# A change to a kernel

A Trainium2 kernel in Tile. Each change is traced through the code before it is run; then its result is given, and at the end why.

## The inputs

The reference program's inputs, by name, type and shape:

~~~text
x: float32 [8, 256, 1024]
ctx_4096: float32 [8, 256, 1024]
L0_attn_q_weight: float32 [1024, 1024]
L0_attn_q_scale: float32 [1024]
L0_attn_k_weight: float32 [256, 1024]
L0_attn_k_scale: float32 [256]
L0_attn_v_weight: float32 [256, 1024]
L0_attn_v_scale: float32 [256]
L0_attn_o_weight: float32 [1024, 1024]
L0_attn_o_scale: float32 [1024]
L0_xattn_Wq_d: float32 [1024, 128]
L0_xattn_W_qk: float32 [128, 1024]
L0_xattn_Wkv_d: float32 [1024, 64]
L0_xattn_Wv_u: float32 [64, 1024]
L0_ffn_U1: float32 [1024, 256]
L0_ffn_V1: float32 [256, 5504]
L0_ffn_U2: float32 [2752, 256]
L0_ffn_V2: float32 [256, 1024]
L0_ffn_b1: float32 [5504]
L0_ffn_b2: float32 [1024]
~~~

## The kernel

This version passes the check below.

~~~python
from contextlib import ExitStack
import numpy as np
import concourse.bass as bass
import concourse.tile as tile
from concourse import mybir
from concourse.masks import make_identity
from concourse._compat import with_exitstack
F32 = mybir.dt.float32
F32R = mybir.dt.float32r
U8 = mybir.dt.uint8
AF = mybir.ActivationFunctionType
ALU = mybir.AluOpType
AX = mybir.AxisListType
PSUM = bass.MemoryType.PSUM
P = 128
FMAX = float(np.finfo(np.float32).max)
@with_exitstack
def decoder_layer(
    ctx: ExitStack,
    tc: tile.TileContext,
    x: bass.AP,
    cx: bass.AP,
    qw: bass.AP,
    qs: bass.AP,
    kw: bass.AP,
    ks: bass.AP,
    vw: bass.AP,
    vs: bass.AP,
    ow: bass.AP,
    os_: bass.AP,
    wqd: bass.AP,
    wqk: bass.AP,
    wkvd: bass.AP,
    wvu: bass.AP,
    u1: bass.AP,
    v1: bass.AP,
    u2: bass.AP,
    v2: bass.AP,
    b1: bass.AP,
    b2: bass.AP,
    out: bass.AP,
):
    nc = tc.nc
    B, S, E = x.shape
    NT = B * S // P
    TB = S // P
    EC = E // P
    H, KVH, HD = 32, 8, 32
    KVD = KVH * HD
    XH, XD = 16, 64
    R = u1.shape[1]
    RC = R // P
    INTER = u2.shape[0]
    NF = (INTER + P - 1) // P
    FULL = INTER // P
    LAST = INTER - FULL * P
    xf = x.rearrange("b (t p) e -> (b t) p e", p=P)
    cf = cx.rearrange("b (t p) e -> (b t) p e", p=P)
    of = out.rearrange("b (t p) e -> (b t) p e", p=P)
    const = ctx.enter_context(tc.tile_pool(name="const", bufs=1, side="left"))
    stat = ctx.enter_context(tc.tile_pool(name="stat", bufs=1, side="left"))
    small = ctx.enter_context(tc.tile_pool(name="small", bufs=4, side="left"))
    dram = ctx.enter_context(tc.tile_pool(name="dram", bufs=1, space=bass.MemoryType.DRAM))
    wt = ctx.enter_context(tc.tile_pool(name="weights", bufs=1, side="right"))
    psA = ctx.enter_context(tc.tile_pool(name="psA", bufs=2, space=PSUM))
    psB = ctx.enter_context(tc.tile_pool(name="psB", bufs=1, space=PSUM))
    pss = ctx.enter_context(tc.tile_pool(name="pss", bufs=4, space=PSUM))
    pso = ctx.enter_context(tc.tile_pool(name="pso", bufs=1, space=PSUM))
    xin = ctx.enter_context(tc.tile_pool(name="x_in", bufs=4, side="left"))
    wk_ = ctx.enter_context(tc.tile_pool(name="work", bufs=1, side="left"))
    ident = const.tile([P, P], F32, name="ident")
    make_identity(nc, ident)
    ones = const.tile([P, P], F32, name="ones")
    nc.gpsimd.memset(ones, 1.0)
    mhalf = const.tile([P, TB], F32, name="mhalf")
    nc.gpsimd.memset(mhalf, -0.5)
    x1 = dram.tile([NT, P, E], F32, name="x1")
    x2 = dram.tile([NT, P, E], F32, name="x2")
    dve, act = nc.vector.tensor_copy, nc.scalar.copy
    turn = [0]
    def bank(shape, name):
        turn[0] += 1
        if turn[0] % 3 == 1:
            return psB.tile(shape, F32, tag="psB", name=name)
        return psA.tile(shape, F32, tag="psA", name=name)
    def moments(mv, j, xs):
        st = small.tile([P, 2, 6], F32, tag="st", name="st")
        for h in range(2):
            nc.vector.bn_stats(st[:, h, :], xs[:, h * 512 : (h + 1) * 512])
        nc.vector.bn_aggr(mv[:, j, :], st.rearrange("p a b -> p (a b)"))
    def inv_std(rs, mv):
        nc.gpsimd.tensor_scalar_add(rs, mv[:, :, 1], 1e-5)
        nc.gpsimd.tensor_tensor(rs, rs, mhalf[:, : rs.shape[1]], ALU.pow)
    idle, credit = [], [0.0]
    def need(st):
        while not st.ready:
            idle.pop(0)()
    def statistics(st, mv, rs, tiles, first=False):
        st.ready = False
        def piece(j, h):
            if h == 0:
                st.six = small.tile([P, 2, 6], F32, tag="st", name="st")
            nc.vector.bn_stats(st.six[:, h, :], tiles[j][:, h * 512 : (h + 1) * 512])
            if h == 1:
                nc.vector.bn_aggr(mv[:, j, :], st.six.rearrange("p a b -> p (a b)"))
                if j == TB - 1:
                    inv_std(rs, mv)
                    st.ready = True
        pieces = [lambda j=j, h=h: piece(j, h) for j in range(TB) for h in range(2)]
        idle[:] = pieces + idle if first else idle + pieces
    mv2 = [stat.tile([P, TB, 2], F32, name=f"mv2_{b}") for b in range(B)]
    rs2 = [stat.tile([P, TB], F32, name=f"rs2_{b}") for b in range(B)]
    mv3 = [stat.tile([P, TB, 2], F32, name=f"mv3_{b}") for b in range(B)]
    rs3 = [stat.tile([P, TB], F32, name=f"rs3_{b}") for b in range(B)]
    def normed_half(x_, mv, rs, h):
        xn = wk_.tile([P, 512], F32, tag="xn", name="xn", bufs=2)
        nc.vector.tensor_scalar(
            xn, x_[:, h * 512 : (h + 1) * 512], mv, rs, ALU.subtract, ALU.mult
        )
        return xn
    def four_T(src, name):
        ps = bank([P, 4, P], name)
        for k in range(4):
            nc.tensor.transpose(ps[:, k, :], src[:, k * P : (k + 1) * P], ident)
        return ps
    class State:
        pass
    later, ripe = [], []
    def settle():
        now = list(ripe)
        ripe[:] = later
        later.clear()
        for f in now:
            f()
    class Part:
        def __init__(self, us, main, ahead=None):
            self.us, self.main, self.todo = us, main, ahead
        def ahead(self):
            if self.todo is not None:
                self.todo()
                self.todo = None
    queue = []
    def run_part():
        settle()
        p = queue.pop(0)
        p.ahead()
        if queue:
            queue[0].ahead()
        p.main()
        credit[0] += p.us
        while idle and credit[0] > 1.7:
            credit[0] -= 1.7
            idle.pop(0)()
        if not idle:
            credit[0] = 0.0
    qT_w = [wt.tile([P, EC, P], F32R, tag=f"qw{c}", name=f"qT_w{c}") for c in range(EC)]
    kT_w = wt.tile([P, EC, KVD], F32R, tag="kw", name="kT_w")
    vT_w = wt.tile([P, EC, KVD], F32R, tag="vw", name="vT_w")
    oT_w = wt.tile([P, EC, E], F32R, tag="ow", name="oT_w")
    v_sc = wt.tile([P, KVD], F32, tag="v_sc", name="v_sc")
    o_sc = wt.tile([P, E], F32, tag="o_sc", name="o_sc")
    def load_x(b):
        out = []
        for t in range(TB):
            xs = xin.tile([P, E], F32, tag="xin", name="xs")
            nc.sync.dma_start(xs, xf[b * TB + t])
            out.append(xs)
        return out
    xb, xr = {}, {}
    prow = wk_.tile([20, P], F32, tag="z", name="prow", bufs=2)
    for gh in range(2):
        nc.sync.dma_start(
            prow[gh * 4 : (gh + 1) * 4, :].rearrange("r (j d) -> r j d", d=HD),
            qs[gh * 512 : (gh + 1) * 512].rearrange("(j r d) -> r j d", j=4, r=4),
        )
    nc.sync.dma_start(prow[8:10, :], ks.rearrange("(c p) -> c p", p=P))
    nc.sync.dma_start(prow[10:12, :], vs.rearrange("(c p) -> c p", p=P))
    nc.sync.dma_start(prow[12:20, :], os_.rearrange("(c p) -> c p", p=P))
    pcol = wt.tile([P, 20], F32, name="pcol")
    ps = bank([P, 20], "ps_p")
    nc.tensor.transpose(ps, prow, ident[:20, :20])
    nc.vector.tensor_copy(pcol, ps)
    scol = wt.tile([P, 20], F32, name="scol")
    blocks = []
    def block(put, t, col, w, q=False, o=False):
        a = State()
        a.put, a.t, a.col, a.rows, a.q, a.o = put, t, col, w, q, o
        blocks.append(a)
    def columns(dst, t):
        return lambda e0: dst[:, e0 : e0 + 4, t * P : (t + 1) * P]
    for t in range(2):
        block(columns(kT_w, t), t, 8 + t, kw)
    for c in range(2):
        block(columns(qT_w[c], 0), c, c, qw, q=True)
    for t in range(2):
        block(columns(vT_w, t), t, 10 + t, vw)
    for c in range(2, EC):
        block(columns(qT_w[c], 0), c, c, qw, q=True)
    for t in range(EC):
        block(columns(oT_w, t), t, 12 + t, ow, o=True)
    room = ["oh1a", "oh1b", "ol1a", "ol1b", "oh0b", "ol0b", "oh0a", "ol0a"]
    where = room + room[:6] + room[:4] + room[:2]
    after = {}
    for i in range(len(room), len(where)):
        last = max(k for k in range(i) if where[k] == where[i])
        after.setdefault(last, []).append(i)
    def weight_load(i):
        a = blocks[i]
        a.w = wk_.tile([P, E], F32, tag=where[i], name="w")
        if a.q:
            gh, r = a.t // 4, a.t % 4
            for j in range(4):
                r0 = ((gh * 4 + j) * 4 + r) * HD
                nc.sync.dma_start(a.w[j * HD : (j + 1) * HD, :], a.rows[r0 : r0 + HD, :])
        elif a.o:
            rows = a.rows[a.t * P : (a.t + 1) * P, :]
            for c in range(EC):
                nc.sync.dma_start(
                    a.w[:, c * P : (c + 1) * P].rearrange("p (j d) -> p j d", d=HD),
                    rows.rearrange("p (g j r d) -> p g r j d", g=2, j=4, r=4)[:, c // 4, c % 4],
                )
        else:
            nc.sync.dma_start(a.w, a.rows[a.t * P : (a.t + 1) * P, :])
    def weight_sum(i):
        a = blocks[i]
        total = small.tile([P, 1], F32, tag="rs", name="total")
        nc.vector.tensor_reduce(total, a.w, AX.X, ALU.add, apply_absolute_value=True)
        s = small.tile([P, 1], F32, tag="s", name="s")
        nc.vector.tensor_scalar(s, total, 1.0 / E, 1e-8, ALU.mult, ALU.max)
        nc.gpsimd.tensor_scalar_mul(total, total, 0.0)
        nc.gpsimd.tensor_add(s, s, total)
        nc.gpsimd.tensor_mul(scol[:, a.col : a.col + 1], s, pcol[:, a.col : a.col + 1])
    def weight_turn(i):
        a = blocks[i]
        for h in range(2):
            nc.scalar.activation(
                a.put(4 * h), four_T(a.w[:, h * 512 : (h + 1) * 512], "ps_w"), AF.Sign
            )
    def weight_next(i):
        weight_turn(i)
        weight_sum(i)
        for k in after.get(i, []):
            weight_load(k)
    def scale_part(col0, n, dst):
        box = {}
        def ahead():
            box["dg"] = wk_.tile([P, n, P], F32, tag="xn", name="dg", bufs=2)
            for k in range(n):
                nc.gpsimd.tensor_scalar_mul(
                    box["dg"][:, k, :], ident, scol[:, col0 + k : col0 + k + 1]
                )
        def main():
            ps = bank([P, n, P], "ps_d")
            for k in range(n):
                nc.tensor.matmul(ps[:, k, :], ones, box["dg"][:, k, :], start=True, stop=True)
            nc.vector.tensor_copy(dst, ps.rearrange("p k c -> p (k c)"))
        return Part(0.3 * n, main, ahead)
    def weight(i):
        return Part(1.1, lambda: weight_next(i))
    def split(hi, lo, src):
        nc.scalar.copy(hi, src)
        nc.vector.tensor_sub(lo, src, hi)
    def nan_to_num(dst, y, shape, then):
        fin = wk_.tile(shape, U8, tag="fin", name="fin", bufs=2)
        tmp = wk_.tile(shape, F32, tag="z", name="tmp", bufs=2)
        nc.vector.tensor_scalar(dst, y, 0.0, 1e6, ALU.max, ALU.min)
        nc.gpsimd.tensor_scalar(tmp, y, 0.0, -1e6, ALU.min, ALU.max)
        nc.gpsimd.tensor_add(dst, dst, tmp)
        nc.vector.tensor_scalar(fin, y, 0.0, 0.0, ALU.mult, ALU.is_equal)
        def finish():
            nc.vector.copy_predicated(dst, fin, y)
            if then is not None:
                then()
        later.append(finish)
    def ln_parts(st, b):
        def ahead(q):
            t, h = q // 2, q % 2
            need(st)
            st.xn = getattr(st, "xn", {})
            st.xn[q] = normed_half(xb[b][t], st.mv[:, t, 0:1], st.rs[:, t : t + 1], h)
        def main(q):
            t, h = q // 2, q % 2
            if q == 0:
                st.xh = wk_.tile([P, EC, S], F32R, tag="xh", name="xh")
                st.xl = wk_.tile([P, EC, S], F32R, tag="xl", name="xl")
            ps = four_T(st.xn.pop(q), "ps_t")
            e4, t4 = slice(h * 4, (h + 1) * 4), slice(t * P, (t + 1) * P)
            split(st.xh[:, e4, t4], st.xl[:, e4, t4], ps)
        return [Part(0.5, lambda q=q: main(q), lambda q=q: ahead(q)) for q in range(2 * TB)]
    def ln_moments(st, b):
        st.mv = small.tile([P, TB, 2], F32, tag="mv1", name="mv1")
        st.rs = small.tile([P, TB], F32, tag="rs1", name="rs1")
        statistics(st, st.mv, st.rs, xb[b], first=True)
    def proj_T(st, w, col0, dst, then=None):
        box = {}
        def main(i):
            if i == 0:
                box["ps"] = bank([P, 2, S], "ps_q")
                box["y"] = wk_.tile([P, 2, S], F32, tag="y", name="y", bufs=2)
            ps, y = box["ps"], box["y"]
            for e in range(EC):
                for x_ in (st.xh, st.xl):
                    nc.tensor.matmul(
                        ps[:, i, :],
                        w(i, e),
                        x_[:, e, :],
                        start=(e == 0 and x_ is st.xh),
                        stop=(e == EC - 1 and x_ is st.xl),
                    )
            if i == 1:
                for k in range(2):
                    nc.scalar.activation(
                        y[:, k, :], ps[:, k, :], AF.Copy,
                        scale=scol[:, col0 + k : col0 + k + 1],
                    )
                nan_to_num(dst(), y, [P, 2, S], then)
        return [Part(2.0, lambda i=i: main(i)) for i in range(2)]
    def first_chunk(st, w, col, dst, scale=None):
        ps = bank([P, S], "ps_q1")
        for e in range(EC):
            for x_ in (st.xh, st.xl):
                nc.tensor.matmul(
                    ps, w(e), x_[:, e, :],
                    start=(e == 0 and x_ is st.xh),
                    stop=(e == EC - 1 and x_ is st.xl),
                )
        y = wk_.tile([P, S], F32, tag="y", name="y1", bufs=2)
        nc.scalar.activation(y, ps, AF.Copy, scale=scol[:, col : col + 1])
        fin = wk_.tile([P, S], U8, tag="fin", name="fin", bufs=2)
        tmp = wk_.tile([P, S], F32, tag="z", name="tmp", bufs=2)
        nc.vector.tensor_scalar(dst, y, 0.0, 1e6, ALU.max, ALU.min)
        nc.vector.tensor_scalar(tmp, y, 0.0, -1e6, ALU.min, ALU.max)
        nc.vector.tensor_scalar(fin, y, 0.0, 0.0, ALU.mult, ALU.is_equal)
        nc.vector.tensor_add(dst, dst, tmp)
        nc.vector.copy_predicated(dst, fin, y)
        if scale is not None:
            nc.vector.tensor_scalar_mul(dst, dst, scale)
    def q_parts(st, c0):
        return proj_T(
            st, lambda i, e: qT_w[c0 + i][:, e, :], c0, lambda: st.qT[:, c0 : c0 + 2, :]
        )
    K_SCALE = float(1.0 / np.sqrt(np.float32(HD)))
    def k_parts(st):
        def dst():
            st.kT = wk_.tile([P, 2, S], F32, tag="kT", name="kT", bufs=2)
            st.qT = wk_.tile([P, EC, S], F32, tag="qT", name="qT", bufs=2)
            return st.kT
        def then():
            nc.vector.tensor_scalar_mul(st.kT, st.kT, K_SCALE)
        return proj_T(st, lambda i, e: kT_w[:, e, i * P : (i + 1) * P], 8, dst, then)
    def v_parts(st):
        box = {}
        def main(t):
            if t == 0:
                box["ps"] = bank([P, TB, KVD], "ps_v")
                box["y"] = wk_.tile([P, TB, KVD], F32, tag="y", name="y", bufs=2)
            ps, y = box["ps"], box["y"]
            for e in range(EC):
                for x_ in (st.xh, st.xl):
                    nc.tensor.matmul(
                        ps[:, t, :],
                        x_[:, e, t * P : (t + 1) * P],
                        vT_w[:, e, :],
                        start=(e == 0 and x_ is st.xh),
                        stop=(e == EC - 1 and x_ is st.xl),
                    )
            if t == TB - 1:
                for k in range(TB):
                    nc.vector.tensor_mul(y[:, k, :], ps[:, k, :], v_sc)
                st.v = wk_.tile([P, TB, KVD], F32, tag="v", name="v", bufs=2)
                nan_to_num(st.v, y, [P, TB, KVD], None)
        return [Part(2.0, lambda t=t: main(t)) for t in range(TB)]
    def o_parts(st, t, h):
        b = st.b
        g = b * TB + t
        box = {}
        def main(half):
            if half == 0:
                box["ps"] = bank([P, 512], "ps_o")
            ps = box["ps"]
            for c in range(half * EC // 2, (half + 1) * EC // 2):
                for o_ in (st.oh, st.ol):
                    nc.tensor.matmul(
                        ps,
                        o_[c // 4][:, c % 4, t * P : (t + 1) * P],
                        oT_w[:, c, h * 512 : (h + 1) * 512],
                        start=(c == 0 and o_ is st.oh),
                        stop=(c == EC - 1 and o_ is st.ol),
                    )
            if half:
                y = wk_.tile([P, 512], F32, tag="y", name="y", bufs=2)
                nc.vector.tensor_mul(y, ps, o_sc[:, h * 512 : (h + 1) * 512])
                z = wk_.tile([P, 512], F32, tag="z", name="z", bufs=2)
                def then():
                    xs = xr[b][t][:, h * 512 : (h + 1) * 512]
                    nc.gpsimd.tensor_add(xs, xs, z)
                    if h == 1:
                        later.append(leave)
                def leave():
                    nc.gpsimd.dma_start(x1[g], xr[b][t])
                    if t == TB - 1:
                        statistics(xts[b], mv2[b], rs2[b], xr[b])
                nan_to_num(z, y, [P, 512], then)
        return [Part(2.0, lambda i=i: main(i)) for i in range(2)]
    def turned(p):
        ps = bank([P, TB, S], "ps_pt")
        for k in range(TB):
            for t in range(TB):
                nc.tensor.transpose(
                    ps[:, k, t * P : (t + 1) * P], p[:, t, k * P : (k + 1) * P], ident
                )
        pT = wk_.tile([P, TB, S], F32, tag="pT", name="pT", bufs=4)
        nc.scalar.copy(pT, ps)
        return pT
    class Self:
        def __init__(self, st, c):
            self.st, self.c = st, c
        def scores(self):
            st, c = self.st, self.c
            s = [pss.tile([P, TB, S], F32, tag="pss", name="s") for _ in range(4)]
            for t in range(TB):
                for j in range(4):
                    p0 = 32 * j
                    nc.tensor.matmul(
                        s[j][:, t, :],
                        st.qT[p0 : p0 + 32, c, t * P : (t + 1) * P],
                        st.kT[p0 : p0 + 32, c // 4, :],
                        start=True,
                        stop=True,
                    )
            return s
        def sums(self):
            self.po = pso.tile([P, 2, S], F32, tag="pso", name="po")
            for t in range(TB):
                nc.tensor.transpose(
                    self.po[:4, 1, t * P : (t + 1) * P], self.sm[:, t, :], ident
                )
            self.rT = wk_.tile([4, S], F32, tag="rT", name="rT")
            nc.vector.tensor_copy(self.rT, self.po[:4, 1, :])
        def spread(self):
            self.rb = wk_.tile([P, S], F32, tag="rb", name="rb")
            nc.scalar.dma_start(
                self.rb,
                self.rT.unsqueeze(1).to_broadcast([4, HD, S]),
            )
        def weighted(self, pTs):
            for k in range(TB):
                for j in range(4):
                    g, p0 = 4 * (self.c // 4) + j, 32 * j
                    nc.tensor.matmul(
                        self.po[p0 : p0 + 32, 0, :],
                        self.st.v[:, k, g * HD : (g + 1) * HD],
                        pTs[j][:, k, :],
                        start=(k == 0),
                        stop=(k == TB - 1),
                    )
        def early(self):
            pass
        def late(self):
            st, c = self.st, self.c
            if c == 0:
                i = st.b % 2
                st.oh, st.ol = [
                    [wk_.tile([P, 4, S], F32R, tag=f"{n}{i}{h}", name=n) for h in "ab"]
                    for n in ("oh", "ol")
                ]
            nc.vector.tensor_mul(self.rb, self.po[:, 0, :], self.rb)
            split(st.oh[c // 4][:, c % 4, :], st.ol[c // 4][:, c % 4, :], self.rb)
    class Cross:
        def __init__(self, st, c):
            self.st, self.c = st, c
        def scores(self):
            st, c = self.st, self.c
            s = [pss.tile([P, TB, S], F32, tag="pss", name="s") for _ in range(4)]
            for i in range(2):
                for t in range(TB):
                    for j in range(2):
                        p0 = XD * j
                        nc.tensor.matmul(
                            s[2 * i + j][:, t, :],
                            st.cqk[p0 : p0 + XD, 2 * c + i, t * P : (t + 1) * P],
                            st.ckv[p0 : p0 + XD, :],
                            start=True,
                            stop=True,
                        )
            return s
        def sums(self):
            pass
        def spread(self):
            pass
        def weighted(self, pTs):
            self.po = pso.tile([P, 2, S], F32, tag="pso", name="po")
            for i in range(2):
                for k in range(TB):
                    for j in range(2):
                        nc.tensor.matmul(
                            self.po[XD * j : XD * (j + 1), i, :],
                            self.st.ckvT[:, k, :],
                            pTs[2 * i + j][:, k, :],
                            start=(k == 0),
                            stop=(k == TB - 1),
                        )
        def early(self):
            self.ol = wk_.tile([P, 2, S], F32, tag=("oh0a", "oh0b")[self.c % 2], name="ol")
            nc.vector.tensor_copy(self.ol, self.po)
        def late(self):
            ps = bank([P, TB, 4 * XD], "ps_o")
            for t in range(TB):
                for i in range(2):
                    nc.tensor.matmul(
                        ps[:, t, i * P : (i + 1) * P],
                        self.ol[:, i, t * P : (t + 1) * P],
                        xw.wvu[:, 2 * self.c + i, :],
                        start=True,
                        stop=True,
                    )
            y = wk_.tile([P, TB, 4 * XD], F32, tag="y", name="y", bufs=2)
            nc.vector.tensor_mul(
                y.rearrange("p t (h d) -> p (t h) d", h=4),
                ps.rearrange("p t (h d) -> p (t h) d", h=4),
                self.sm.rearrange("p t h -> p (t h)").unsqueeze(2).to_broadcast([P, 4 * TB, XD]),
            )
            for t in range(TB):
                xs = self.st.x[t][:, self.c * 4 * XD : (self.c + 1) * 4 * XD]
                nc.gpsimd.tensor_add(xs, xs, y[:, t, :])
    def step(cur, prev, parts, extra=None):
        s = cur.scores()
        nm = small.tile([P, 4, TB], F32, tag="nm", name="nm")
        cur.sm = small.tile([P, TB, 4], F32, tag="sm", name="sm")
        due = prev.prev if prev is not None else None
        if due is not None:
            due.early()
        pTs = []
        for j in range(4):
            nc.vector.tensor_reduce(nm[:, j, :], s[j], AX.X, ALU.max, negate=True)
            if prev is not None:
                pTs.append(turned(prev.p[j]))
        for p in queue[: min(parts, 2)]:
            p.ahead()
        if due is not None:
            due.late()
        cur.p, cur.prev = [], prev
        exps = []
        def exp(j, t):
            if t == 0:
                cur.p.append(wk_.tile([P, TB, S], F32, tag="p", name="p", bufs=4))
            nc.scalar.activation(
                cur.p[j][:, t, :], s[j][:, t, :], AF.Exp,
                bias=nm[:, j, t : t + 1], accum_out=cur.sm[:, t, j : j + 1],
            )
        exps = [(j, t) for j in range(4) for t in range(TB)]
        pe, sc = 0.0, 1.0
        for k in range(parts):
            pe += queue[0].us
            while exps and sc < pe:
                exp(*exps.pop(0))
                sc += 0.49
            if k and k == parts - 1 and prev is not None:
                prev.spread()
            run_part()
            if k == 0 and prev is not None:
                prev.sums()
            if k == 0 and extra is not None:
                extra()
        for e in exps:
            exp(*e)
        if parts < 2 and prev is not None:
            if not parts:
                prev.sums()
            prev.spread()
        if not parts and extra is not None:
            extra()
        nc.vector.reciprocal(cur.sm, cur.sm)
        if prev is not None:
            prev.weighted(pTs)
            prev.prev = None
        return cur
    xw = State()
    xs_of = {}
    def cross_weights():
        w = wt.tile([P, 2, E], F32, tag="kw", name="w_down")
        xw.wqd = w[:, 0, :].rearrange("p (e l) -> p e l", e=EC)
        xw.wkvd = w[:, 1, :].rearrange("p (e a l) -> p e a l", e=EC, a=2)
        w = wt.tile([P, 2, E], F32, tag="vw", name="w_up")
        xw.wqk = w[:, 0, :]
        xw.wvu = w[:, 1, :].rearrange("p (i c) -> p i c", i=EC)
        nc.gpsimd.memset(w[:, 1, :], 0.0)
        nc.sync.dma_start(xw.wqd, wqd.rearrange("(e p) l -> p e l", p=P))
        nc.sync.dma_start(xw.wqk, wqk)
        for i in range(2):
            nc.sync.dma_start(xw.wkvd[:, :, i, :], wkvd.rearrange("(e p) l -> p e l", p=P))
        for j in range(2):
            nc.sync.dma_start(
                xw.wvu[XD * j : XD * (j + 1), :, XD * j : XD * (j + 1)],
                wvu.rearrange("l (i j d) -> l i j d", j=2, d=XD)[:, :, j, :],
            )
    def cross_x(st):
        st.x = []
        if st.b >= 3:
            need(fbs[(st.b - 3) // 2].half[(st.b - 3) % 2])
        for t in range(TB):
            xs = wt.tile([P, E], F32, tag=f"qw{2 * (st.b % 3) + t}", name="x1t")
            nc.sync.dma_start(xs, x1[st.b * TB + t])
            st.x.append(xs)
    def cross_c(st):
        st.c = []
        for t in range(TB):
            c = wt.tile([P, E], F32, tag=f"qw{6 + t}", name="c")
            nc.sync.dma_start(c, cf[st.b * TB + t])
            st.c.append(c)
    def ctx_parts(st, copies):
        def main(q):
            t, h = q // 2, q % 2
            if q == 0:
                st.cT = wk_.tile([P, EC, S], F32, tag="xh", name="cT")
            ps = four_T(st.c[t][:, h * 512 : (h + 1) * 512], "ps_c")
            copies[h](st.cT[:, h * 4 : (h + 1) * 4, t * P : (t + 1) * P], ps)
        return [Part(0.5, lambda q=q: main(q)) for q in range(2 * TB)]
    def ckv_part(st):
        def main():
            ps = bank([P, S], "ps_k")
            for e in range(EC):
                nc.tensor.matmul(
                    ps,
                    xw.wkvd[:, e].rearrange("p a l -> p (a l)"),
                    st.cT[:, e, :],
                    start=(e == 0),
                    stop=(e == EC - 1),
                )
            both = wk_.tile([P, 2, S], F32, tag="kT", name="ckv", bufs=2)
            st.ckv = both[:, 0, :]
            st.ckvT = both[:, 1, 0:P].rearrange("p (k l) -> p k l", k=TB)
            nc.vector.tensor_copy(st.ckv, ps)
        return [Part(3.5, main)]
    def ckvT_part(st):
        def main():
            ps = bank([P, TB, XD], "ps_kt")
            for k in range(TB):
                nc.tensor.transpose(
                    ps[:, k, :], st.ckv[0:XD, k * P : (k + 1) * P], ident[0:XD, 0:XD]
                )
            nc.vector.tensor_copy(st.ckvT, ps)
        return [Part(0.3, main)]
    def lnx_parts(st):
        def ahead(q):
            t, h = q // 2, q % 2
            need(st)
            st.xn = getattr(st, "xn", {})
            st.xn[q] = normed_half(st.x[t], mv2[st.b][:, t, 0:1], rs2[st.b][:, t : t + 1], h)
        def main(q):
            t, h = q // 2, q % 2
            if q == 0:
                st.xT = wk_.tile([P, EC, S], F32, tag="xl", name="xT")
            ps = four_T(st.xn.pop(q), "ps_t")
            dve(st.xT[:, h * 4 : (h + 1) * 4, t * P : (t + 1) * P], ps)
        return [Part(0.5, lambda q=q: main(q), lambda q=q: ahead(q)) for q in range(2 * TB)]
    def cq_part(st):
        def main():
            ps = bank([P, S], "ps_q")
            for e in range(EC):
                nc.tensor.matmul(
                    ps, xw.wqd[:, e, :], st.xT[:, e, :], start=(e == 0), stop=(e == EC - 1)
                )
            st.cq = wk_.tile([P, S], F32, tag="v", name="cq", bufs=2)
            nc.vector.tensor_scalar_mul(st.cq, ps, 1.0 / 8.0)
        return [Part(3.5, main)]
    def cqk_parts(st, copies):
        def main(i):
            if i == 0:
                st.cqk = wk_.tile([P, EC, S], F32, tag="qT", name="cqk", bufs=2)
            ps = bank([P, 2, S], "ps_qk")
            for k in range(2):
                c = 2 * i + k
                nc.tensor.matmul(
                    ps[:, k, :], xw.wqk[:, c * P : (c + 1) * P], st.cq, start=True, stop=True
                )
            copies[i % 2](st.cqk[:, 2 * i : 2 * i + 2, :], ps)
        return [Part(0.9, lambda i=i: main(i)) for i in range(EC // 2)]
    def x_leave(st):
        for t in range(TB):
            nc.gpsimd.dma_start(x2[st.b * TB + t], st.x[t])
        statistics(fbs[st.b // 2].half[st.b % 2], mv3[st.b], rs3[st.b], st.x)
    BT = 2 * TB
    W = BT * P
    NB = NT // BT
    fw = State()
    def v1_of(r, i, f, n):
        if r == 0:
            return fw.v1a[:, i * INTER + f * P : i * INTER + f * P + n]
        return fw.v1b[i][f // 8][:, (f % 8) * P : (f % 8) * P + n]
    def ffn_load_a():
        w = wt.tile([P, EC * E], F32, tag="ow", name="w_ffn")
        fw.v1a = w[:, 0 : 2 * INTER]
        fw.u1 = w[:, 2 * INTER : 2 * INTER + EC * R].rearrange("p (e r) -> p e r", e=EC)
        nc.sync.dma_start(fw.u1, u1.rearrange("(e p) r -> p e r", p=P))
        nc.sync.dma_start(fw.v1a, v1[0:P, :])
        fw.b2 = wt.tile([P, E], F32, tag="o_sc", name="b2_sb")
        nc.sync.dma_start(fw.b2, b2.partition_broadcast(P))
    def ffn_load_b():
        tags = ["oh1a", "oh1b", "ol1a", "ol1b", "ol0a", "ol0b"]
        fw.v1b = []
        for i in range(2):
            row = []
            for k in range(3):
                n = min(1024, INTER - k * 1024)
                w = wk_.tile([P, 1024], F32, tag=tags[i * 3 + k], name="v1b")
                c0 = i * INTER + k * 1024
                nc.sync.dma_start(w[:, 0:n], v1[P : 2 * P, c0 : c0 + n])
                row.append(w)
            fw.v1b.append(row)
    def ffn_bias_load():
        fw.b1_row = wk_.tile([2 * NF, P], F32, tag="rT", name="b1_row")
        nc.gpsimd.memset(fw.b1_row, 0.0)
        for i in range(2):
            nc.sync.dma_start(
                fw.b1_row[i * NF : i * NF + FULL, :],
                b1[i * INTER : i * INTER + FULL * P].rearrange("(c p) -> c p", p=P),
            )
            if LAST:
                nc.sync.dma_start(
                    fw.b1_row[i * NF + FULL : i * NF + FULL + 1, 0:LAST],
                    b1[i * INTER + FULL * P : (i + 1) * INTER].unsqueeze(0),
                )
    def ffn_bias():
        ps = bank([P, 2 * NF], "ps_b")
        nc.tensor.transpose(ps, fw.b1_row, ident[: 2 * NF, : 2 * NF])
        fw.b1 = wt.tile([P, 2 * NF], F32, tag="v_sc", name="b1_col")
        nc.vector.tensor_copy(fw.b1, ps)
    fw.u2 = []
    def u2_load(k, tile):
        w = tile.rearrange("p (f r) -> p f r", r=R)
        f0 = 4 * k
        n = min(4, FULL - f0)
        nc.sync.dma_start(
            w[:, 0:n, :], u2[f0 * P : (f0 + n) * P, :].rearrange("(f p) r -> p f r", p=P)
        )
        if LAST and f0 + n == FULL and n < 4:
            nc.sync.dma_start(w[0:LAST, n, :], u2[FULL * P : INTER, :])
        fw.u2.append(w)
    def ffn_load_u2():
        for k in range(4):
            u2_load(k, xin.tile([P, E], F32, tag="xin", name="u2_sb"))
    def ffn_load_end():
        for k in range(4, (NF + 3) // 4):
            u2_load(k, wk_.tile([P, E], F32, tag=("oh0a", "oh0b")[k - 4], name="u2_sb"))
    def ffn_load_v2():
        fw.v2 = wt.tile([P, RC, E], F32, tag="kw", name="v2_sb")
        for r in range(RC):
            nc.sync.dma_start(fw.v2[:, r, :], v2[r * P : (r + 1) * P, :])
    fbs = []
    for i in range(NB):
        fb = State()
        fb.i = i
        fb.half = [State(), State()]
        fbs.append(fb)
    def ffn_x(fb):
        while idle:
            idle.pop(0)()
        fb.x = []
        for j in range(BT):
            xs = wt.tile([P, E], F32, tag=f"qw{4 * ((fb.i + 1) % 2) + j}", name="x2t")
            nc.sync.dma_start(xs, x2[fb.i * BT + j])
            fb.x.append(xs)
    def head_parts(fb):
        def ahead(q):
            j, h = q // 2, q % 2
            b = fb.i * 2 + j // TB
            need(fb.half[j // TB])
            fb.xn = getattr(fb, "xn", {})
            fb.xn[q] = normed_half(
                fb.x[j], mv3[b][:, j % TB, 0:1], rs3[b][:, j % TB : j % TB + 1], h
            )
        def main(q):
            j, h = q // 2, q % 2
            if q == 0:
                fb.xT = [
                    wk_.tile([P, 4, W], F32, tag="qT", name="xT0", bufs=2),
                    wk_.tile([P, 4, W], F32, tag="xl", name="xT1"),
                ]
            ps = psA.tile([P, 4, P], F32, tag="psA", name="ps_t")
            xn = fb.xn.pop(q)
            for k in range(4):
                nc.tensor.transpose(ps[:, k, :], xn[:, k * P : (k + 1) * P], ident)
            (dve if h else act)(fb.xT[h][:, :, j * P : (j + 1) * P], ps)
        def factor(r):
            if r == 0:
                if fb.i % 2 == 0:
                    fb.pT = wk_.tile([P, RC, W], F32, tag="xh", name="pT")
                else:
                    fb.pT = fw.late[:, 0:RC, :]
            ps = psA.tile([P, W], F32, tag="psA", name="ps_p")
            for e in range(EC):
                nc.tensor.matmul(
                    ps,
                    fw.u1[:, e, r * P : (r + 1) * P],
                    fb.xT[e // 4][:, e % 4, :],
                    start=(e == 0),
                    stop=(e == EC - 1),
                )
            (dve if r else act)(fb.pT[:, r, :], ps)
        return [Part(0.5, lambda q=q: main(q), lambda q=q: ahead(q)) for q in range(2 * BT)] + [
            Part(7.0, lambda r=r: factor(r)) for r in range(RC)
        ]
    def hidden(fb, f):
        n = P if f < FULL else LAST
        hs = []
        for i in range(2):
            ps = pss.tile([P, W], F32, tag="pss", name="ps_h")
            for r in range(RC):
                nc.tensor.matmul(
                    ps[:n],
                    v1_of(r, i, f, n),
                    fb.pT[:, r, :],
                    start=(r == 0),
                    stop=(r == RC - 1),
                )
            hs.append(ps)
        bg = fw.b1[:n, f : f + 1]
        bu = fw.b1[:n, NF + f : NF + f + 1]
        sg = wk_.tile([P, W], F32, tag="p", name="sg", bufs=4)
        nc.scalar.activation(sg[:n], hs[0][:n], AF.Sigmoid, bias=bg)
        nc.vector.scalar_tensor_tensor(sg[:n], hs[0][:n], bg, sg[:n], ALU.add, ALU.mult)
        ac = wk_.tile([P, W], F32, tag="pT", name="ac", bufs=4)
        nc.vector.scalar_tensor_tensor(ac[:n], hs[1][:n], bu, sg[:n], ALU.add, ALU.mult)
        return ac, n
    def down(fb, f, ac, n):
        if f == 0:
            fb.zs = [
                pso.tile([P, W], F32, tag="pso", name="ps_z0"),
                psB.tile([P, W], F32, tag="psB", name="ps_z1"),
            ]
        for r in range(RC):
            nc.tensor.matmul(
                fb.zs[r],
                fw.u2[f // 4][:n, f % 4, r * P : (r + 1) * P],
                ac[:n],
                start=(f == 0),
                stop=(f == NF - 1),
            )
        if f == NF - 1:
            fb.zT = fw.late[:, RC : 2 * RC, :]
            for r, copy in enumerate((dve, act)):
                copy(fb.zT[:, r, :], fb.zs[r])
    def tail(fb, j):
        for h in range(E // 512):
            ps = psA.tile([P, 512], F32, tag="psA", name="ps_o")
            for r in range(RC):
                nc.tensor.matmul(
                    ps,
                    fb.zT[:, r, j * P : (j + 1) * P],
                    fw.v2[:, r, h * 512 : (h + 1) * 512],
                    start=(r == 0),
                    stop=(r == RC - 1),
                )
            y = wk_.tile([P, 512], F32, tag="y", name="y", bufs=2)
            nc.vector.tensor_add(y, ps, fw.b2[:, h * 512 : (h + 1) * 512])
            xs = fb.x[j][:, h * 512 : (h + 1) * 512]
            nc.gpsimd.tensor_add(xs, xs, y)
        nc.sync.dma_start(of[fb.i * BT + j], fb.x[j])
    sts, xts = [], []
    for b in range(B):
        for l in (sts, xts):
            st = State()
            st.b = b
            l.append(st)
    def mixed(a, b):
        out = []
        for i in range(max(len(a), len(b))):
            out += a[i : i + 1] + b[i : i + 1]
        return out
    def o_all(st):
        return [o_parts(st, t, h) for t in range(TB) for h in range(2)]
    def self_plan(b):
        st = sts[b]
        if b == 0:
            nxt = sts[1]
            v0 = v_parts(st)
            ln, k, v = ln_parts(nxt, 1), k_parts(nxt), v_parts(nxt)
            return [
                [weight(4), weight(5), v0[0], scale_part(10, 2, v_sc)]
                + [weight(6), v0[1], weight(7)],
                mixed(q_parts(st, 2) + q_parts(st, 4), [weight(8), weight(9), weight(10)]),
                mixed(q_parts(st, 6), [weight(11), weight(12)]),
                ln[:2] + [weight(13)] + ln[2:],
                mixed(k, [weight(14), weight(15)]),
                mixed(v, [weight(16), weight(17)]),
                mixed(q_parts(nxt, 0), [weight(18), scale_part(12, 4, o_sc[:, 0:512])])
                + [weight(19)],
                mixed(q_parts(nxt, 2), [scale_part(16, 4, o_sc[:, 512:1024])]),
            ]
        o = o_all(sts[b - 1])
        if b + 1 < B:
            nxt = sts[b + 1]
            ln = ln_parts(nxt, b + 1)
            return [
                q_parts(st, 4) + q_parts(st, 6),
                mixed(o[0], ln[:2]),
                mixed(o[1], ln[2:]),
                k_parts(nxt),
                o[2] + v_parts(nxt),
                o[3],
                q_parts(nxt, 0),
                q_parts(nxt, 2),
            ]
        x0 = xts[0]
        ln = lnx_parts(x0)
        return [
            q_parts(st, 4) + q_parts(st, 6),
            o[0],
            o[1],
            mixed(o[2], ln[:2]),
            mixed(o[3], ln[2:]),
            ctx_parts(x0, (dve, act)) + ckv_part(x0),
            cq_part(x0) + ckvT_part(x0),
            cqk_parts(x0, (dve, act)),
        ]
    o7 = []
    def cross_plan(b):
        if b + 1 == B:
            hp = head_parts(fbs[0])
            return [hp[0:4], hp[4:8], hp[8:9], hp[9:10]]
        x_ = xts[b + 1]
        o = o_all(sts[B - 1]) if b == 0 else o7
        o7[:] = o
        c, ln = ctx_parts(x_, (dve, act)), lnx_parts(x_)
        k, q, t, u = ckv_part(x_), cq_part(x_), ckvT_part(x_), cqk_parts(x_, (dve, act))
        if b == 0:
            return [c + k, mixed(o[0], ln[:2]), ln[2:] + q, t + u + o[1]]
        return [c + ln[:2], k + ln[2:], q + (o[b + 1] if b < 3 else []), t + u]
    def self_extra(b, c):
        if b == 0 and c == 1:
            return lambda: ln_moments(sts[1], 1)
        if b + 2 < B and c == EC - 1:
            return lambda: ln_moments(sts[b + 2], b + 2)
    def cross_extra(b, c):
        if c == 2 and b:
            return lambda: x_leave(xts[b - 1])
        if b == 4 and c == 1:
            return ffn_bias
    def self_loads(b, c):
        if c == 0 and b and b - 1 not in xr:
            xr[b - 1] = load_x(b - 1)
        if c == 4 and b + 2 < B:
            xb[b + 2] = load_x(b + 2)
        if b == B - 2 and c == 6:
            cross_weights()
        if b == B - 1:
            if c == 1:
                cross_x(xts[0])
                cross_c(xts[0])
            if c == 2:
                cross_x(xts[1])
                xr[b] = load_x(b)
    def cross_loads(b, c):
        if c == 1 and b + 2 < B:
            cross_c(xts[b + 2])
        if c == 3 and b + 2 < B:
            cross_x(xts[b + 2])
        if c == 0:
            if b == 0:
                cross_c(xts[1])
            if b == 2:
                ffn_load_a()
            if b == 3:
                ffn_load_b()
                ffn_bias_load()
            if b == 4:
                ffn_load_u2()
        if b == B - 2 and c == 3:
            ffn_x(fbs[0])
            ffn_load_v2()
    with tc.manual_schedule(
        engines={
            mybir.EngineType.PE,
            mybir.EngineType.DVE,
            mybir.EngineType.Activation,
            mybir.EngineType.Pool,
            mybir.EngineType.SP,
        }
    ):
        st = sts[0]
        xb[0] = load_x(0)
        for i in range(len(room)):
            weight_load(i)
        ln_moments(st, 0)
        need(st)
        weight_turn(0)
        st.xh = wk_.tile([P, EC, S], F32R, tag="xh", name="xh")
        st.xl = wk_.tile([P, EC, S], F32R, tag="xl", name="xl")
        lo = []
        for q in range(2 * TB):
            t, h = q // 2, q % 2
            xn = wk_.tile([P, 512], F32, tag="p", name="xn0", bufs=4)
            nc.vector.tensor_scalar(
                xn, xb[0][t][:, h * 512 : (h + 1) * 512],
                st.mv[:, t, 0:1], st.rs[:, t : t + 1], ALU.subtract, ALU.mult,
            )
            ps = pss.tile([P, 4, P], F32, tag="pss", name="ps_t")
            for k in range(4):
                nc.tensor.transpose(ps[:, k, :], xn[:, k * P : (k + 1) * P], ident)
            e4, t4 = slice(h * 4, (h + 1) * 4), slice(t * P, (t + 1) * P)
            nc.scalar.copy(st.xh[:, e4, t4], ps)
            lo.append((st.xl[:, e4, t4], ps, st.xh[:, e4, t4]))
        for a in lo:
            nc.vector.tensor_sub(*a)
        weight_turn(1)
        for i in range(2):
            weight_sum(i)
        for i in range(2):
            for k in after.get(i, []):
                weight_load(k)
        st.kT = wk_.tile([P, 2, S], F32, tag="kT", name="kT", bufs=2)
        st.qT = wk_.tile([P, EC, S], F32, tag="qT", name="qT", bufs=2)
        for i in range(2):
            first_chunk(
                st, lambda e: kT_w[:, e, i * P : (i + 1) * P], 8 + i, st.kT[:, i, :], K_SCALE
            )
            weight_next(2 + i)
        for i in range(2):
            first_chunk(st, lambda e: qT_w[i][:, e, :], i, st.qT[:, i, :])
        xb[1] = load_x(1)
        prev = None
        for kind, sts_, plan, loads, extra, n in (
            (Self, sts, self_plan, self_loads, self_extra, EC),
            (Cross, xts, cross_plan, cross_loads, cross_extra, XH // 4),
        ):
            for b in range(B):
                ps_ = plan(b)
                for p in ps_:
                    queue.extend(p)
                for c in range(n):
                    loads(b, c)
                    prev = step(kind(sts_[b], c), prev, len(ps_[c]), extra(b, c))
        pairs = [(fb, f) for fb in fbs for f in range(NF)]
        acs = {}
        def hidden_next(n):
            acs[n] = hidden(*pairs[n])
        prev.prev.early()
        pTs = [turned(p) for p in prev.p]
        prev.prev.late()
        fw.late = None
        hidden_next(0)
        prev.weighted(pTs)
        hidden_next(1)
        prev.early()
        prev.late()
        ffn_load_end()
        fw.late = wt.tile([P, 2 * RC, W], F32, tag="vw", name="late")
        settle()
        settle()
        lag = 2
        for n in range(2, len(pairs) + lag):
            fb, f = pairs[n] if n < len(pairs) else (None, n)
            if fb is not None:
                hidden_next(n)
                if fb.i == 0 and f == 3:
                    x_leave(xts[B - 1])
                elif idle:
                    idle.pop(0)()
                if fb.i + 1 < NB:
                    if f == 6:
                        ffn_x(fbs[fb.i + 1])
                    if f == 8:
                        hp = head_parts(fbs[fb.i + 1])
                        queue.extend(hp)
                        queue[0].ahead()
                    if 9 <= f < 9 + len(hp):
                        run_part()
            m = n - lag
            down(*pairs[m], *acs.pop(m))
            if fb is not None and fb.i and 2 <= f < 2 + BT:
                tail(fbs[fb.i - 1], f - 2)
        for j in range(BT):
            tail(fbs[NB - 1], j)
_INS = [
    "x", "ctx_4096",
    "L0_attn_q_weight", "L0_attn_q_scale", "L0_attn_k_weight", "L0_attn_k_scale",
    "L0_attn_v_weight", "L0_attn_v_scale", "L0_attn_o_weight", "L0_attn_o_scale",
    "L0_xattn_Wq_d", "L0_xattn_W_qk", "L0_xattn_Wkv_d", "L0_xattn_Wv_u",
    "L0_ffn_U1", "L0_ffn_V1", "L0_ffn_U2", "L0_ffn_V2", "L0_ffn_b1", "L0_ffn_b2",
]
_OUTS = [((8, 256, 1024), "float32")]
def kernel(**inputs):
    import numpy as _np
    import concourse.bacc as _bacc
    import concourse.tile as _tile
    from concourse import mybir as _mybir
    from concourse.bass_utils import run_bass_kernel_spmd as _run
    nc = _bacc.Bacc("TRN2", target_bir_lowering=False, num_devices=1)
    arrays, args = {}, []
    for name in _INS:
        a = _np.ascontiguousarray(inputs[name])
        arrays[f"in_{name}_dram"] = a
        args.append(nc.dram_tensor(f"in_{name}_dram", a.shape, _mybir.dt.from_np(a.dtype), kind="ExternalInput").ap())
    for i, (shape, dtype) in enumerate(_OUTS):
        dt = _mybir.dt.from_np(_np.dtype(dtype))
        args.append(nc.dram_tensor(f"out_{i}_dram", shape, dt, kind="ExternalOutput").ap())
    with _tile.TileContext(nc) as tc:
        decoder_layer(tc, *args)
    r = _run(nc, [arrays], core_ids=[0])
    got = tuple(r.results[0][f"out_{i}_dram"] for i in range(len(_OUTS)))
    return got[0]
~~~

## The check

Each version is built for the chip and then run in the instruction-level simulator with its race detector on. The run must end, and the outputs must be finite and agree with the reference within bounds. A version can fail by a data race, a semaphore race, a deadlock, NaN or inf, wrong values, a read of memory that it has not written, or a refusal by the build. The simulator fills memory that was never written with NaN and refuses most reads of bytes that still belong to an earlier tile. Tile gives a tile its slot at its first write; tiles of one tag take their slots in the order in which the code first writes them, while other ready work may be reordered; a deadlock over slots is found when the kernel is built.

## Change 1, to the kernel above

~~~diff
--- before.py
+++ after.py
@@ -412,6 +412,7 @@
         pT = wk_.tile([P, TB, S], F32, tag="pT", name="pT", bufs=4)
         nc.scalar.copy(pT, ps)
         return pT
+    out_ps = [pso.tile([P, 2, S], F32, tag="pso", name="po")]
     class Self:
         def __init__(self, st, c):
             self.st, self.c = st, c
@@ -430,7 +431,7 @@
                     )
             return s
         def sums(self):
-            self.po = pso.tile([P, 2, S], F32, tag="pso", name="po")
+            self.po = out_ps[0]
             for t in range(TB):
                 nc.tensor.transpose(
                     self.po[:4, 1, t * P : (t + 1) * P], self.sm[:, t, :], ident
@@ -535,6 +536,10 @@
             nc.vector.tensor_reduce(nm[:, j, :], s[j], AX.X, ALU.max, negate=True)
             if prev is not None:
                 pTs.append(turned(prev.p[j]))
+                if j == 1:
+                    prev.sums()
+                if j == 2:
+                    prev.spread()
         for p in queue[: min(parts, 2)]:
             p.ahead()
         if due is not None:
@@ -555,19 +560,11 @@
             while exps and sc < pe:
                 exp(*exps.pop(0))
                 sc += 0.49
-            if k and k == parts - 1 and prev is not None:
-                prev.spread()
             run_part()
-            if k == 0 and prev is not None:
-                prev.sums()
             if k == 0 and extra is not None:
                 extra()
         for e in exps:
             exp(*e)
-        if parts < 2 and prev is not None:
-            if not parts:
-                prev.sums()
-            prev.spread()
         if not parts and extra is not None:
             extra()
         nc.vector.reciprocal(cur.sm, cur.sm)
~~~

### Trace

1. The diff, in its order.
   - Hunk 1: `out_ps = [pso.tile([P, 2, S], F32, tag="pso", name="po")]`, one tile of tag `pso` (bufs=1), 2*256*4 = 2048 bytes per partition, one bank.
   - Hunk 2: `Self.sums` takes `self.po = out_ps[0]` in place of a fresh `pso` tile per chunk.
   - Hunk 3: in `step`, inside the loop over j, `prev.sums()` at j == 1 and `prev.spread()` at j == 2. These touch `po[:4, 1, :]`, tag `rT` and tag `rb`.
   - Hunk 4: the old calls go, both those in the parts loop and those in the `parts < 2` branch.

2. Hunk 1: who writes `out_ps[0]` before a read? The `tile()` call writes nothing, so the slot is taken at the first write, the transposes in `sums`. `weighted` then writes `po[p0 : p0 + 32, 0, :]` for p0 = 0, 32, 64, 96, so all 128 partitions of column block 0 are written before `late` reads `self.po[:, 0, :]`. Block 1 is read only on partitions 0 to 3, which the transposes write. No unwritten read follows.

3. Hunk 2: does sharing one bank destroy the earlier chunk's result? At step c=2, `prev` is chunk 1 and `due` is chunk 0. `prev.sums()` now writes block 1 while block 0 still holds chunk 0's product, which `due.late()` reads afterwards.
   - A transpose may clear `has_written` bits over the bank and quadrant, but the Trainium skill's PSUM page states that only bits are cleared and bytes the instruction does not write keep their data.
   - Chunk 0's accumulation ended at k = 1 (`stop=(k == TB - 1)`) in the previous step, so no open group loses its bits.
   - Chunk 1's `weighted` starts with `start=True` and comes after `due.late()` in the code, so block 0 is overwritten only after its read.
   The data in the shared bank survives. Accesses by two engines to the same bank of one tile are ordered by Tile's bank tracking.

4. Does the shared tile block the later `pso` users? `Cross.weighted` first writes a new `pso` tile at the end of the second cross step. In that step `due` is the last `Self` chunk, and its `late` has already been emitted. All accessors of `out_ps[0]` therefore precede the new first write, and the slot can be freed. This closes.

5. Hunk 3, `sums`: its inputs are `self.sm`, inverted by `nc.vector.reciprocal(cur.sm, cur.sm)` at the end of the previous step. `rT` has one slot; its last reader is the previous chunk's `spread` DMA, emitted one step earlier. The new `rT` write waits for that DMA, which precedes it. Taken alone, this closes.

6. Hunk 3, `spread`: it does `self.rb = wk_.tile([P, S], F32, tag="rb", name="rb")` and starts a DMA into it from `nc.scalar`. The pool is `tc.tile_pool(name="work", bufs=1, side="left")`, and the call passes no `bufs`, so tag `rb` has one slot. Question: is the preceding `rb` tile finished with at that point?
   - In the passing code, `spread` ran in or after the parts loop, later than `due.late()`. The accessors of the old `rb` all came before the new first write.
   - In the changed code, the j loop comes before `if due is not None: due.late()`. `late` still uses the old tile: `nc.vector.tensor_mul(self.rb, self.po[:, 0, :], self.rb)`, then `split(..., self.rb)`.

7. The first trips by hand.
   - c=0 of batch 0: `prev` is None. No `sums`, no `spread`.
   - c=1: `prev` = chunk 0 and `due` = None, since chunk 0 was stored with `cur.prev` = None. At j=1 `sums` runs; at j=2 `spread` gives `rb` its only slot for chunk 0. Nothing contends. `weighted` follows at the end.
   - c=2: `prev` = chunk 1, `due` = chunk 0. At j=2 `prev.spread()` first-writes chunk 1's `rb`. The slot belongs to chunk 0's `rb`, whose accessors include chunk 0's `late`, not yet emitted. The DMA must wait for the release of that tile.

8. Can the release come while the DMA waits? The last accessors of chunk 0's `rb` are the DVE `tensor_mul`, the ScalarE `nc.scalar.copy(hi, src)` of `split` and the DVE `nc.vector.tensor_sub(lo, src, hi)`. The DMA is issued by `nc.scalar`, and `manual_schedule` names `mybir.EngineType.Activation` among its engines, so the ACT stream keeps the written order: the `rb` DMA, then the `pT` copy of `turned(prev.p[3])`, then `split`'s copy. The Trainium skill's DMA page says a semaphore wait for a DMA happens on the issuing sequencer before dispatch. The ACT stream therefore stops at the DMA, before `split`'s copy.
   The cycle is: chunk 1's `rb` DMA waits for the slot; the slot waits for `split`'s copy and for the subtraction that reads its result; `split`'s copy stands behind the DMA in the ACT stream. It cannot be broken.

9. Could reordering save it? `split`'s copy would have to be placed ahead of the DMA in the ACT stream, which the listed manual engines do not permit. Could the new `rb` use another slot? Tag `rb` appears only in `spread`, without `bufs=`, so there is one slot. Could chunk 0's tile count as dead? `late` names `self.rb` of the `due` object, which is the older tile, so it is live.

10. Does the fault recur? A middle trip, batch 3 at c=4, has `prev` = chunk 3 and `due` = chunk 2, with the same order. The first cross step has `prev` = the last Self chunk and `due` = the one before it, again the same. The second cross step has `prev` of kind `Cross`, whose `spread` is `pass`. The pattern is thus met at nearly every Self step, beginning with the third.

11. Hunk 4: do the removed calls leave any step without `sums` or `spread`? The new calls depend only on `prev is not None`, so plans with 0, 1 or more parts are all covered, and `prev.weighted(pTs)` still finds `self.po` set. This closes.

12. Weighing. The shared PSUM tile removes the `pso` slot conflict that an early `sums` would have met, and its data stays correct. The `rb` buffer received no such treatment: at step c=2 its next tile is written before the last uses of its predecessor, with one slot and with a needed ScalarE copy queued behind the waiting DMA. This does not depend on timing, and it precedes any value being compared. The forecast is a deadlock over the `rb` slot, found when the kernel is built.

Verdict before the run: it deadlocks (chance of passing: 3 in 100).

### Result

The version deadlocked.

~~~text
DeadlockException: Deadlock detected!
Tile rb_919 (needed by I-920, InstDMACopy from kernel.py::443) is waiting for a slot of tag 'rb' (without tag= or offset=, a tile's tag is its name) of pool 'work' (bufs=1); all of that tag's slots are held by rb_664.
Tile ps_w_969 (needed by I-970, InstMatmult from kernel.py::124) is waiting for a slot of tag 'psA' of pool 'psA' (bufs=2); all of that tag's slots are held by ps_pt_922, ps_w_963.
Tile w_982 (needed by I-983, InstDMACopy from kernel.py::218) is waiting for a slot of tag 'ol1b' of pool 'work' (bufs=1); all of that tag's slots are held by w_386.
If the tiles on a line above must be live at the same time, raise bufs= for their tag or give some of them another tag.
  line 1095, in kernel: with _tile.TileContext(nc) as tc:
~~~

## Trying a fix

Step 8 found it: I-920 first-writes rb_919 while rb_664 holds tag rb's only slot, and the older chunk's late still needs it. The ps_w_969 and w_982 lines likely follow from that stall. Calling spread after due.late() supplies the release without more space.

~~~diff
--- before.py
+++ after.py
@@ -539,10 +539,10 @@
                 if j == 1:
                     prev.sums()
-                if j == 2:
-                    prev.spread()
         for p in queue[: min(parts, 2)]:
             p.ahead()
         if due is not None:
             due.late()
+        if prev is not None:
+            prev.spread()
         cur.p, cur.prev = [], prev
         exps = []
~~~

The old rb tile's last copy and subtraction now stand before the next rb DMA in the code, so the ACT wait can end. The early sums, the shared bank and a spread before the parts remain, with no added bytes. The remaining risk is the shared bank: quadrant 0 loses its written bits before late reads block 0, though its data stays. A hidden semaphore race is less likely. Chance of passing: 90 in 100.

The patched version passed the check.

The run confirms that placing `prev.spread()` after `due.late()` removes the build deadlock and that no second fault in the check lay behind it; the patched version was not run on a chip. The patch cures the fault. It gives up the place at j == 2, so the DMA no longer comes before `late` and the last `turned` copy. Giving tag `rb` a second slot is another place to mend, if its 1024 bytes per partition can be found; its space was not counted.

## Why change 1 failed

The deciding rule is that a slot is reused only after every use of the earlier tile; it comes from the message and the stated Tile rules. With one slot, the next tile's first write must not stand ahead of such a use in the same engine's written order, nor ahead of anything there that such a use waits for. Before the change the `rb` line was the same, but `spread` came after `due.late()`, which protected it.

On a chip. The build stops while the instructions are being ordered, so no program exists and nothing reaches a chip.

The trace in hindsight. The forecast was right and by the real cause. Steps 6 to 8 decided it and hold. Step 8 rested partly on an inference that `manual_schedule` keeps the written order on Activation; the deadlock reported on tag `rb` supports it. The `psA` and `ol1b` waits were not forecast. The later trips of step 10 were not reached in the failing build. The patched version keeps the shared `out_ps[0]` and the early `sums`, which bears out steps 2 to 4 in the check.

To carry over. When a call that first writes a tile is moved earlier in a manually ordered step, list the uses of the previous tile of that tag that now come after it, and compare the number of live tiles with `bufs`. Check whether one of those uses, or something that it waits for on another engine, is queued on the same engine behind the waiting write.
